# A change to a kernel

A Trainium2 kernel in raw Bass. Each change is traced through the code before it is run; then its result is given, and at the end why.

## The inputs

The reference program's inputs, by name, type and shape:

~~~text
L0_attn_x: float32 [4, 1024, 128]
L0_attn_w_q: float32 [128, 1024]
L0_attn_w_k: float32 [128, 1024]
L0_attn_w_v: float32 [128, 1024]
L0_attn_w_proj: float32 [1024, 128]
L0_attn_b_proj: float32 [128]
L0_attn_ln_gamma: float32 [128]
L0_attn_ln_beta: float32 [128]
L0_ffn_gate_w: float32 [32, 128]
L0_ffn_gate_bias: float32 [32]
L0_ffn_w_gate: float32 [32, 64, 128]
L0_ffn_w_up: float32 [32, 64, 128]
L0_ffn_w_down: float32 [32, 128, 64]
L0_ffn_sh_gate: float32 [128, 128]
L0_ffn_sh_up: float32 [128, 128]
L0_ffn_sh_down: float32 [128, 128]
L1_attn_W_qkv: float32 [128, 384]
L1_attn_b_qkv: float32 [384]
L1_attn_W_out: float32 [128, 128]
L1_attn_b_out: float32 [128]
L1_ffn_Wg: float32 [128, 8]
L1_ffn_bg: float32 [8]
L1_ffn_W1: float32 [8, 128, 512]
L1_ffn_b1: float32 [8, 512]
L1_ffn_W2: float32 [8, 512, 128]
L1_ffn_b2: float32 [8, 128]
L1_ffn_gamma: float32 [128]
L1_ffn_beta: float32 [128]
L2_attn_A_real: float32 [128]
L2_attn_A_imag: float32 [128]
L2_attn_B_real: float32 [128]
L2_attn_B_imag: float32 [128]
L2_attn_C_real: float32 [128]
L2_attn_C_imag: float32 [128]
L2_attn_D: float32 [128]
L2_ffn_w_router: float32 [128, 8]
L2_ffn_b_router: float32 [8]
L2_ffn_w1: float32 [8, 128, 512]
L2_ffn_b1: float32 [8, 512]
L2_ffn_w2: float32 [8, 512, 128]
L2_ffn_b2: float32 [8, 128]
L3_attn_Wq: float32 [128, 256]
L3_attn_bq: float32 [256]
L3_attn_Wk: float32 [128, 256]
L3_attn_bk: float32 [256]
L3_attn_Wv: float32 [128, 256]
L3_attn_bv: float32 [256]
L3_attn_Wg: float32 [128, 256]
L3_attn_bg: float32 [256]
L3_attn_Wo: float32 [256, 128]
L3_attn_bo: float32 [128]
L3_ffn_index_b: int32 [256]
L3_ffn_index_t: int32 [256]
L3_ffn_sw1: float32 [64, 128]
L3_ffn_sb1: float32 [64]
L3_ffn_sw2: float32 [64, 128]
L3_ffn_sb2: float32 [64]
L3_ffn_sw3: float32 [128, 64]
L3_ffn_sb3: float32 [128]
L3_ffn_s_ln_g: float32 [64]
L3_ffn_s_ln_b: float32 [64]
L3_ffn_sg_w: float32 [1, 128]
L3_ffn_sg_b: float32 [1]
L3_ffn_eg_w: float32 [8, 128]
L3_ffn_eg_b: float32 [8]
L3_ffn_exp_bias: float32 [8]
L3_ffn_ew1: float32 [8, 64, 128]
L3_ffn_eb1: float32 [8, 64]
L3_ffn_ew2: float32 [8, 64, 128]
L3_ffn_eb2: float32 [8, 64]
L3_ffn_ew3: float32 [8, 128, 64]
L3_ffn_eb3: float32 [8, 128]
L3_ffn_sel_ln_g: float32 [64]
L3_ffn_sel_ln_b: float32 [64]
~~~

## The kernel

This version passes the check below. Parts that the changes do not touch are left out, as marked.

~~~python
import concourse.bass as bass
from concourse import mybir
from contextlib import ExitStack
F32 = mybir.dt.float32
F16 = mybir.dt.float16
BF16 = mybir.dt.bfloat16
I32 = mybir.dt.int32
U32 = mybir.dt.uint32
ALU = mybir.AluOpType
ACT = mybir.ActivationFunctionType
AX = mybir.AxisListType
P = 128
D = 128
BATCH, SEQ = 4, 1024
TOK = BATCH * SEQ
NT = TOK // P
CH = 512
NCH = TOK // CH
TPC = CH // P
DMA = 16
# ... lines 21 to 24 left out
    def __init__(self, nc, name):
        self.nc, self.name, self.stack, self.sems = nc, name, ExitStack(), []
# ... lines 27 to 33 left out
    def sb(self, name, shape, dt=F32):
        return self.stack.enter_context(self.nc.sbuf_tensor(f"{self.name}_{name}", shape, dt))
    def ps(self, name, shape, dt=F32):
        return self.stack.enter_context(self.nc.psum_tensor(f"{self.name}_{name}", shape, dt))
    def sem(self, name):
        self.sems.append(self.nc.alloc_semaphore(f"{self.name}_{name}"))
        return self.sems[-1]
# ... lines 41 to 43 left out
    def __init__(self, eng, sem):
        self.eng, self.sem, self.n = eng, sem, 0
    def __call__(self, ins, base=0):
# ... lines 47 to 55 left out
        cleared, made = st.sem("cleared"), st.sem("made")
        block = st.block()
        @block.gpsimd
        def _(pool):
            nc.gpsimd.memset(ident[:], 0.0).then_inc(cleared, 1)
            pool.wait_ge(cleared, 1)
            nc.gpsimd.affine_select(out=ident[:], in_=ident[:], compare_op=ALU.not_equal, fill=1.0, base=0,
                                    pattern=[[-1, P]], channel_multiplier=1).then_inc(made, 1)
            pool.wait_ge(made, 1)
class FirstNorm:
    NG = 4
    GT = NT // NG
    def __init__(self, st, nc, ident, x_d, x, xn, xnT, turns):
        self.nc, self.ident, self.x_d, self.x, self.xn, self.xnT, self.turns = nc, ident, x_d, x, xn, xnT, turns
        self.stats, self.moments = st.sb("stats", [P, NT, 6]), st.sb("moments", [P, NT, 2])
        self.var, self.std, self.rstd, self.shift = (st.sb(n, [P, NT]) for n in ("norm_var", "norm_std", "norm_rstd", "norm_shift"))
        self.loaded = [st.sem(f"x_in{g}") for g in range(self.NG)]
        self.step, self.var_ready, self.std_ready, self.xn_ready, self.scale_ready, self.turned, self.evacuated = (
            st.sem(n) for n in ("norm_step", "var_ready", "std_ready", "xn_ready", "scale_ready", "x_turned", "x_evacuated"))
# ... lines 75 to 78 left out
    def load(self, sp):
        for g in range(self.NG):
            sp.dma_start(self.x[:, self.own(g), :], rows(self.x_d)[:, self.own(g), :]).then_inc(self.loaded[g], DMA)
    def begin(self, dve):
        self.dve, self.link = dve, Chain(dve, self.step)
    def statistics(self, g):
        V, c = self.nc.vector, self.own(g)
# ... lines 86 to 94 left out
        V, c = self.nc.vector, self.own(g)
        self.dve.wait_ge(self.std_ready, g + 1)
        self.link(V.reciprocal(self.rstd[:, c], self.std[:, c]))
        V.scalar_tensor_tensor(out=self.shift[:, c].unsqueeze(2), in0=self.moments[:, c, 0:1], scalar=-1.0, in1=self.rstd[:, c].unsqueeze(2),
                               op0=ALU.mult, op1=ALU.mult).then_inc(self.scale_ready, 1)
    def normalise_first(self):
        V = self.nc.vector
# ... lines 102 to 115 left out
    def turn(self, pe, g):
        pe.wait_ge(self.xn_ready, g + 1)
        if g >= 2:
            pe.wait_ge(self.evacuated, g - 1)
        for n, t in enumerate(self.tiles(g)):
            last = self.nc.tensor.transpose(self.turns[g % 2][:, n * P:(n + 1) * P], self.xn[:, t, :], self.ident[:])
        last.then_inc(self.turned, 1)
# ... lines 123 to 161 left out
        half_max, ones = st.sb("half_max", [P, heads, KT, 2]), st.sb("ones", [P, 32])
# ... lines 163 to 171 left out
        small = st.ps("small", [P, CH])
# ... lines 173 to 182 left out
        block = st.block()
# ... lines 184 to 191 left out
        def inputs():
            tokens = [(xnT[:, b * SEQ:(b + 1) * SEQ], [x[:, b * SEQ:(b + 1) * SEQ] for x in x_all], X_SCALE) for b in range(BATCH)]
            return tokens[:1] + [(w_in[:, n, :], [part[:, n, :] for part in w_all], W_SCALE) for n in range(3)] + tokens[1:]
# ... lines 195 to 522 left out
            def turn(i, c, any_before):
                dve.wait_ge(merged, NC * i + c + 1)
                if any_before:
                    dve.wait_ge(shift_out, DMA * BLOCKS * (NC * (i - 1) + c + 1))
                V.transpose(nmaxT[:, c, :], nmax[:, c, :]).then_inc(max_ready, 1)
# ... lines 528 to 592 left out
class NarrowInputs:
    HEADS, R, HG, PAIR = 16, 8, 4, 2
    NP, COL, NG, ROWS = HG // PAIR, P // HG, HEADS // HG, P // PAIR
    Q_PARTS, K_PARTS = (0, 0, 1, 1, 0, 2), (0, 1, 0, 1, 2, 0)
    KT = SEQ // P
    LOADS = 2 * len(Q_PARTS) * PAIR
    FIRST_STORES = 2 * 3 + NG
    STORES = FIRST_STORES
    def __init__(self, ctx, nc, q_d, k_d, v_d):
        self.nc, self.q_d, self.k_d, self.v_d = nc, q_d, k_d, v_d
        sb = lambda name, shape, dt: ctx.enter_context(nc.sbuf_tensor(f"narrow_{name}", shape, dt))
        self.qe, self.ke = (sb(n, [P, 2, self.NP, SEQ], BF16) for n in ("qe", "ke"))
        self.v = sb("v", [P, 2, self.KT, self.HG, self.COL], F32)
        self.late, self.late_v = [sb(f"late{n}", [P, 2, SEQ], BF16) for n in range(3)], sb("late_v", [P, self.KT, D], F32)
        sem = lambda name: nc.alloc_semaphore(f"narrow_{name}")
        self.loaded, self.v_loaded = ([sem(f"{n}{s}") for s in range(2)] for n in ("loaded", "v_loaded"))
        self.filled, self.first_stored, self.stored = sem("filled"), sem("first_stored"), sem("inputs_stored")
# ... lines 610 to 616 left out
    def load(self, sp, i, slot):
        b, g, count = i // self.NG, i % self.NG, self.HG * self.R
        for dst, src, order in ((self.qe, self.q_d, self.Q_PARTS), (self.ke, self.k_d, self.K_PARTS)):
            for blk, part in enumerate(order):
                parts = src[part][bass.ds(g * count, count), bass.ds(b * SEQ, SEQ)].rearrange("(m n r) t -> n r m t", n=self.PAIR, r=self.R)
                for n in range(self.PAIR):
                    row = n * self.ROWS + blk * self.R
                    sp.dma_start(dst[row:row + self.R, slot, :, :], parts[n]).then_inc(self.loaded[slot], DMA)
    def store_late(self, sp):
        cols, width = slice(TOK - SEQ, TOK), self.HG * self.R
        for j, dst in enumerate((self.q_d, self.k_d)):
# ... lines 628 to 638 left out
def narrow_attention_stage(nc, inputs, o_d, l_d, max_d, owner_d, attention, beside):
    R, HG, PAIR, NP, COL, NG, KT = (inputs.R, inputs.HG, inputs.PAIR, inputs.NP, inputs.COL, inputs.NG, inputs.KT)
    STACK = len(inputs.Q_PARTS) * R
    ROWS = inputs.ROWS
# ... lines 643 to 658 left out
    with Stage(nc, "attn1") as st:
        qe, ke, v, loaded, v_loaded, LOADS = inputs.qe, inputs.ke, inputs.v, inputs.loaded, inputs.v_loaded, inputs.LOADS
# ... lines 661 to 672 left out
        peeked, maxed, merged, max_ready, scored, exped, weighed, read_out = (
            st.sem(n) for n in ("peeked", "maxed", "merged", "max_ready", "scored", "exped", "weighed", "read_out"))
        block = st.block()
        SHIFTS = PAIR
        STORES = 2 * HG
        BLOCKS = P // BLK
# ... lines 679 to 739 left out
        def _(pool):
            for c in range(NQ):
                nc.gpsimd.memset(nmax[:, c, :], 0.0).then_inc(cleared, 1)
            for half in range(NQ):
                nc.gpsimd.memset(out[:, half, 0:1], 0.0).then_inc(stored[half], 1)
            def hold(n):
                pool.wait_ge(scored, U * (n // SENDS) + LEAD + n % SENDS * (U - LEAD) // SENDS)
            job.run(pool, nc, hold)
# ... lines 748 to 855 left out
def broadcast_rows(vec, n=P):
    return vec.partition_broadcast(n)
def output_projection(nc, name, o_d, sums_d, scale, w, bias, residual, s, beside=None):
    KH = o_d.shape[0] // P
    with Stage(nc, name) as st:
# ... lines 861 to 869 left out
        projected, summed, biased = st.sem("projected"), st.sem("summed"), st.sem("biased")
        block = st.block()
# ... lines 872 to 878 left out
        def _(pool):
            if job:
                job.run(pool, nc)
        @block.sync
        def _(sp):
            if job:
                job.load(sp)
            sp.dma_start(wt[:], w.rearrange("(k p) d -> p k d", p=P)).then_inc(consts, DMA)
            sp.dma_start(bias_b[:], broadcast_rows(bias)).then_inc(consts, DMA)
            def load(i, slot, first):
                if not first:
                    sp.wait_ge(projected, i - 1)
                sp.dma_start(o[:, slot, :, :], o_d.rearrange("(k p) t -> p k t", p=P)[:, :, bass.ds(i * CH, CH)]
                             ).then_inc(o_loaded[slot], DMA)
                if sums_d is not None:
                    sp.dma_start(sums[:, slot, :, :], sums_d.rearrange("(k p) t -> p k t", p=P)[:, :, bass.ds(i * CH, CH)]
                                 ).then_inc(o_loaded[slot], DMA)
            iterations(sp, load)
# ... lines 897 to 937 left out
def project_and_route_stage(nc, ident, o_d, w, bias, s, xnT, router, router_bias, beside, gated):
# ... lines 939 to 941 left out
    with Stage(nc, "out0") as st:
# ... lines 943 to 945 left out
        wr, wT = st.sb("wr", [E, D]), st.sb("wT", [P, E])
# ... lines 947 to 952 left out
        before = st.sb("before", [P, 8, 8])
# ... lines 954 to 957 left out
        turned_w = st.ps("turned_w", [P, E])
        turned = st.ps("turned", [E, 2, TURN * P])
        job = beside(st)
        consts, projected, biased, summed = (st.sem(n) for n in ("consts", "projected", "biased", "summed"))
        o_loaded = [st.sem(f"o_loaded{n}") for n in range(2)]
        names = ("router_in", "made", "w_turned", "w_ready", "logits", "route_step", "scored", "share_ready", "share_turned", "share_copied", "share_out")
        (router_in, made, w_turned, w_ready, logits, route_step, scored, share_ready, share_turned, share_copied, share_out) = (st.sem(n) for n in names)
        gated_in = st.sem("gated_in")
        block = st.block()
# ... lines 967 to 988 left out
        def _(pool):
            nc.gpsimd.memset(before[:], 1.0).then_inc(made, 1)
            pool.wait_ge(made, 1)
            nc.gpsimd.affine_select(out=before[:], in_=before[:], compare_op=ALU.is_ge, fill=0.0, base=-1,
                                    pattern=[[1, 8], [-1, 8]], channel_multiplier=0).then_inc(made, 1)
            job.square(pool, nc)
# ... lines 995 to 1024 left out
        def _(act):
            job.root(act, nc)
            act.wait_ge(logits, 1)
            nc.scalar.activation(score[:], lg[:], ACT.Sigmoid).then_inc(scored, 1)
            for n in range(NT // TURN):
                act.wait_ge(share_turned, n + 1)
                nc.scalar.activation(share[:, n * TURN * P:(n + 1) * TURN * P], turned[:, n % 2, :], ACT.Copy).then_inc(share_copied, 1)
        @block.vector
        def _(dve):
# ... lines 1034 to 1112 left out
            take(6)
            for k in range(8, job.LOG):
# ... lines 1115 to 1121 stand in the diff
    norm = s_norm or f_norm
    picks = not f_turned and f_d.shape[0] == 2 * TOK
    last_stage = x_out is not None
    with Stage(nc, name) as st:
        f = None if f_turned else st.sb("f", [P, NT, D])
# ... lines 1127 to 1131 left out
        ftp = st.ps("ftp", [P, 2, GT, D]) if f_turned else None
        tp = st.ps("tp", [P, 2, GT * P])
        consts, dve_step, f_tp = st.sem("consts"), st.sem("dve_step"), st.sem("f_tp")
        loaded = [st.sem(f"loaded{g}") for g in range(NG)]
        var_in, std_in, factors_in, normed_in, ready_in = (st.sem(f"{n}_in") for n in ("var", "std", "factors", "normed", "ready"))
# ... lines 1137 to 1142 stand in the diff
        @block.sync
        def _(sp):
            for g in range(NG):
                for j, dst in enumerate((f, f2) if picks else () if f_turned else (f,)):
                    sp.dma_start(dst[:, grp(g), :], rows(f_d[j * TOK:(j + 1) * TOK, :])[:, grp(g), :]).then_inc(loaded[g], DMA)
# ... lines 1148 to 1153 stand in the diff
                    sp.dma_start(rows(x_out)[:, grp(g), :], x[:, grp(g), :]).then_inc(stored, DMA)
                elif xn_d is not None:
                    sp.wait_ge(xn_ready, g + 1)
# ... lines 1157 to 1162 stand in the diff
            link = Chain(dve, dve_step)
            def statistics(n, src, eps, ready):
                for t in range(GT):
                    last = V.bn_stats(stats[:, n, t, :], src[:, t, :])
# ... lines 1167 to 1233 left out
        def _(pe):
            def turn_f(g):
                if g >= 2:
                    pe.wait_ge(gated, g - 1)
                for t in range(GT):
                    last = nc.tensor.transpose(ftp[:, g % 2, t, :], f_d[:, (g * GT + t) * P:(g * GT + t + 1) * P], ident[:])
                last.then_inc(f_tp, 1)
            if f_turned:
                for g in range(2):
                    turn_f(g)
# ... lines 1244 to 1249 stand in the diff
                        pe.wait_ge(evacuated, g - 1)
# ... lines 1251 to 1256 stand in the diff
                act.wait_ge(var_in, g + 1)
                nc.scalar.activation(std[:, 0, :], var[:, 0, :], ACT.Sqrt).then_inc(std_in, 1)
# ... lines 1259 to 1263 left out
            def silu(g):
                if f_turned:
# ... lines 1266 to 1284 left out
            def evacuate(g):
                act.wait_ge(turned, g + 1)
                nc.scalar.activation(xnT[:, g * GT * P:(g + 1) * GT * P], tp[:, g % 2, :], ACT.Copy).then_inc(evacuated, 1)
# ... lines 1288 to 1290 left out
            for g in range(NG):
# ... lines 1292 to 1297 left out
                if not last_stage:
# ... lines 1299 to 1306 stand in the diff
    def __init__(self, ctx, nc, weights, share_d):
        self.HT = 17
        self.nc, self.weights, self.share_d = nc, weights, share_d
        self.raw = ctx.enter_context(nc.sbuf_tensor("gated_raw", [P, 3, self.HT, P], F32))
        self.powers = ctx.enter_context(nc.sbuf_tensor("gated_powers", [P, SsmPowers.KEPT, SEQ], F32))
        self.stored = nc.alloc_semaphore("powers_stored")
    def load(self, sp, loaded):
        w_gate, w_up, w_down, sh_gate, sh_up, sh_down = self.weights
        for n, (src, sh) in enumerate(((w_gate, sh_gate), (w_up, sh_up), (w_down, sh_down))):
            own = self.raw[:, n, 0:self.HT - 1, :]
            if n < 2:
                sp.dma_start(own, src.rearrange("(k e) i h -> (e i) k h", e=2)).then_inc(loaded, DMA)
# ... lines 1319 to 1321 left out
def gated_experts_stage(nc, ident, xnT, gated, fT):
# ... lines 1323 to 1333 left out
    with Stage(nc, "experts0") as st:
# ... lines 1335 to 1346 left out
        first_up, second_up, w_turned, w_high, w_split, x_high, x_split = (
            st.sem(n) for n in ("first_up", "second_up", "w_turned", "w_high", "w_split", "x_high", "x_split"))
        block = st.block()
# ... lines 1350 to 1354 left out
        def piece(n):
# ... lines 1356 to 1372 left out
        def _(pe):
# ... lines 1374 to 1384 left out
            def product(out, ws, cols, xs, own, start, stop):
# ... lines 1386 to 1488 left out
class ExpertWeights:
    LOADS, OTHERS = 1, 2
    UNROLL = 4
    def __init__(self, ctx, nc, name, weights_d, blocks):
        self.weights_d, self.blocks = weights_d, blocks
        E, _, F = weights_d[0].shape
        sb = lambda n, shape, dt=F32: ctx.enter_context(nc.sbuf_tensor(f"{name}_{n}", shape, dt))
        self.w1, self.w2, self.b2 = sb("w1", [P, self.UNROLL, F]), sb("w2", [P, E * F]), sb("b2", [P, E * D])
        self.raw_b1, self.expert = sb("raw_b1", [E * F // P, P]), sb("expert", [1, blocks], I32)
        self.x = sb("x", [P, self.UNROLL, ROW])
    def load(self, sp, loaded):
        w2_d = self.weights_d[2]
        sp.dma_start(self.w2[:].rearrange("p (k d) -> p k d", d=D), w2_d.rearrange("e (k p) d -> p (e k) d", p=P)).then_inc(loaded, DMA)
# ... lines 1502 to 1520 left out
class RowScatter:
    def __init__(self, st, held, send_d, share_d, xs_d, weights, blank_d=None):
        self.held, self.send_d, self.share_d, self.xs_d, self.weights, self.blank_d = held, send_d, share_d, xs_d, weights, blank_d
# ... lines 1524 to 1526 left out
        self.loaded, self.sent, self.weights_in = st.sem("send_loaded"), st.sem("sent"), st.sem("weights_in")
# ... lines 1528 to 1532 left out
    def load(self, sp):
        sp.dma_start(self.send[:], self.send_d[:]).then_inc(self.loaded, DMA)
        sp.dma_start(self.share[:], self.share_d[:]).then_inc(self.loaded, DMA)
# ... lines 1536 to 1552 left out
    def copy(self, nc):
        nc.scalar.activation(self.rows[:, :, 0:D], self.held[:], ACT.Copy).then_inc(self.copied, 1)
# ... lines 1555 to 1580 left out
    def __init__(self, ctx, nc, o_d, sums_d, inv_d, scale, w, bias, s):
        self.nc, self.o_d, self.sums_d, self.inv_d, self.scale, self.w, self.bias, self.s = nc, o_d, sums_d, inv_d, scale, w, bias, s
        self.heads = sums_d.shape[0]
        assert TOK == P // self.heads * CH
        sb = lambda n, shape: ctx.enter_context(nc.sbuf_tensor(f"project_{n}", shape, F32))
        self.o, self.wt, self.bias_b = sb("o", [P, TOK]), sb("wt", [P, D]), sb("bias", [P, D])
        self.EARLY_STORES = 2 * NarrowInputs.HG * (BATCH - 1) * NarrowInputs.NG
    def within(self, st):
        self.inv, self.sums = st.sb("attn_inv", [P, NCH, CH]), st.sb("attn_sums", [P, CH])
        self.sums_in, self.inv_out, self.o_in, self.inverted, self.scaled, self.divided, self.projected, self.summed = (
            st.sem(n) for n in ("sums_in", "inv_out", "o_in", "inverted", "scaled", "divided", "proj_done", "proj_summed"))
        self.inv_in = [st.sem(f"inv_in{n}") for n in range(NCH)]
        return self
# ... lines 1594 to 1602 left out
    def load(self, sp):
        own = slice(TOK - SEQ, TOK)
        sp.dma_start(self.sums[:], self.pieces(self.sums_d)).then_inc(self.sums_in, DMA)
        sp.dma_start(self.o[:, own], self.o_d[:, own]).then_inc(self.o_in, DMA)
# ... lines 1607 to 1615 left out
        V = self.nc.vector
# ... lines 1617 to 1638 left out
def sorted_experts_stage(nc, name, ident, xs_d, weights, y_d, job=None):
    E = 8
    F = 4 * D
    FT = F // P
# ... lines 1643 to 1662 left out
        loaded, w1_in = ([st.sem(f"{n}{u}") for u in range(UNROLL)] for n in ("loaded", "w1_in"))
        if job:
            job.within(st)
        block = st.block()
# ... lines 1667 to 1830 left out
def column(vec):
    return vec.rearrange("(p a) -> p a", a=1)
# ... lines 1833 to 1849 left out
        score, shifted, mask, hot, weight, rank, place, place2 = (
            st.sb(n, full) for n in ("score", "shifted", "mask", "hot", "weight", "rank", "place", "place2"))
        pair, pair2 = st.sb("pair", four), st.sb("pair2", four)
        before = st.sb("before", [P, E, E])
        earlier, ones = st.sb("earlier", [P, P]), st.sb("ones", [P, P])
# ... lines 1855 to 1862 left out
        ps = st.ps("ps", [P, SLOTS, CH])
# ... lines 1864 to 1866 left out
        w_in, consts, filled, high, rested, middle, low, v_ready, stored = (st.sem(n) for n in names)
        names = ("router_in", "built", "zero_made", "zeroed", "logits", "shifted_ready", "exped", "route_step", "mask_ready", "counted",
                 "maps_ready", "maps_stored")
        (router_in, built, zero_made, zeroed, logits, shifted_ready, exped, route_step, mask_ready, counted, maps_ready, maps_stored) = (
            st.sem(n) for n in names)
        block = st.block()
        def part(n, j, start, width):
            return parts[n][:, j, start:start + width] if start < EARLY else later.late[n][:, j, start - EARLY:start - EARLY + width]
# ... lines 1875 to 2117 left out
    def __init__(self, st, A_r, A_i, B_r, B_i, C_r, C_i, kept_d, kept, stored):
        self.vecs, self.kept_d, self.kept, self.stored = (A_r, A_i, B_r, B_i, C_r, C_i), kept_d, kept, stored
        self.par, self.cols = st.sb("par", [P, 6]), st.sb("cols", [P, 13])
        self.turns, self.turn_tmp = st.sb("turns", [P, 3, self.LOG]), st.sb("turn_tmp", [P, 3])
        self.tmp, self.tmp2 = st.sb("tmp", [P, SEQ]), st.sb("tmp2", [P, SEQ])
        self.par_in, self.step, self.squared, self.rooted, self.finished = (
            st.sem(n) for n in ("par_in", "step", "squared", "rooted", "finished"))
        self.based, self.turn_step, self.turned, self.doubled = (st.sem(n) for n in ("based", "turn_step", "turned", "doubled"))
    def load(self, sp):
        for n, vec in enumerate(self.vecs):
            sp.dma_start(self.par[:, n:n + 1], column(vec)).then_inc(self.par_in, DMA)
# ... lines 2129 to 2138 left out
        self.dve, self.V, self.link = dve, nc.vector, Chain(dve, self.step)
        V, link = self.V, self.link
# ... lines 2141 to 2189 left out
        last = self.V.tensor_tensor(self.sn, self.sn, self.t, ALU.mult)
# ... lines 2191 to 2195 left out
    def turn(self, part, k):
        return self.turns[:, part, k:k + 1]
    def square(self, pool, nc):
        G, link = nc.gpsimd, Chain(pool, self.turn_step)
# ... lines 2200 to 2219 left out
        V, link, n = self.V, self.link, 1 << k
# ... lines 2221 to 2225 left out
        link(V.scalar_tensor_tensor(out=Er[:, n:2 * n], in0=Ei[:, 0:n], scalar=nsn, in1=tmp[:, 0:n], op0=ALU.mult, op1=ALU.add))
        last = V.scalar_tensor_tensor(out=Ei[:, n:2 * n], in0=Er[:, 0:n], scalar=sn, in1=tmp2[:, 0:n], op0=ALU.mult, op1=ALU.add)
# ... lines 2228 to 2233 left out
        V, link, tmp, tmp2 = self.V, self.link, self.tmp, self.tmp2
        Er, Ei, Wr, Wi = (self.kept[:, n, :] for n in range(4))
        link(V.tensor_scalar(tmp[:], Er, self.wr, None, ALU.mult))
        link(V.scalar_tensor_tensor(out=Wr, in0=Ei, scalar=self.nwi, in1=tmp[:], op0=ALU.mult, op1=ALU.add))
        link(V.tensor_scalar(tmp2[:], Ei, self.wr, None, ALU.mult))
        V.scalar_tensor_tensor(out=Wi, in0=Er, scalar=self.wi, in1=tmp2[:], op0=ALU.mult, op1=ALU.add).then_inc(self.finished, 1)
def combine_and_send_stage(nc, ident, x, s, f_d, f_norm, xnT, w, bias, blocks, xs_d, weights, powers_d, skip):
    NG = 4
    GT = NT // NG
# ... lines 2243 to 2247 left out
    wide = [P, GT, D]
# ... lines 2249 to 2257 left out
        score, shifted, mask, weight, keep, rank, place = (
            st.sb(n, each) for n in ("score", "shifted", "mask", "weight", "keep", "rank", "place"))
# ... lines 2260 to 2583 left out
class RoutedInputs:
    LOADS = 13
    def __init__(self, ctx, nc, index_b, index_t, sg_w, sg_b, eg_w, eg_b, exp_bias, ew1, eb1, ew2, eb2, ew3, eb3, ln_g, ln_b):
        sb = lambda n, shape, dt=F32: ctx.enter_context(nc.sbuf_tensor(f"chosen_{n}", shape, dt))
        self.M, E, H = index_b.shape[0] // P, 8, 64
        M, F, FT = self.M, E * H, E * H // P
# ... lines 2590 to 2605 left out
    def load(self, sp, index_in, inputs_in):
        for m in range(self.M):
            for dst, src in ((self.ib, self.index_b), (self.it, self.index_t)):
                sp.dma_start(dst[:, m:m + 1], column(src[m * P:(m + 1) * P])).then_inc(index_in, DMA)
        for dst, src in self.pairs:
            sp.dma_start(dst, src).then_inc(inputs_in, DMA)
    def number(self, V, link, row_ready):
# ... lines 2613 to 2615 left out
            link(V.tensor_tensor(f[:], f[:], self.neg[:], ALU.add))
        link(V.scalar_tensor_tensor(out=self.fb[:], in0=self.fb[:], scalar=float(SEQ), in1=self.ft[:], op0=ALU.mult, op1=ALU.add))
# ... lines 2618 to 2654 stand in the diff
        pmix = st.ps("pmix", [P, HALF, BATCH * P])
# ... lines 2656 to 2668 stand in the diff
        uses = lambda n: PIECES + FILLS * n
        x_b = xnT[:].rearrange("d (b t) -> d b t", b=BATCH)
        KV, SUM, GATE = 1, 5, 7
        bank_of = lambda base, at: piece[:, (base + at) % 2, :]
        @block.sync
        def _(sp):
# ... lines 2675 to 2684 stand in the diff
                own = slice(g * TPC, (g + 1) * TPC)
                sp.wait_ge(y_copied, g + 1)
                sp.dma_start(rows(f_d)[:, own, :], y[:, own, :]).then_inc(stored, DMA)
            sp.wait_ge(stored, DMA * NCH)
# ... lines 2689 to 2707 stand in the diff
            pool.wait_ge(gathered, DMA * chosen.M)
        @block.tensor
        def _(pe):
            mm = nc.tensor.matmul
            def project(n, p, at, base):
                bank = bank_of(base, at)
                if base + at >= 2:
                    pe.wait_ge(emptied, base + at - 1)
# ... lines 2716 to 2742 left out
            def body(n, first, final):
# ... lines 2744 to 2772 left out
                if not final:
                    for m in range(2):
# ... lines 2775 to 2779 left out
                        last.then_inc(filled, 1)
# ... lines 2781 to 2787 left out
                if first:
                    pe.wait_ge(out_in, 2 * DMA)
                pe.wait_ge(m_copied, n + 1)
                for b in range(BATCH):
# ... lines 2792 to 2817 stand in the diff
            project_group(NCH - 1)
        @block.scalar
        def _(act):
            def take_kT(n, base):
                act.wait_ge(filled, base + 1)
                nc.scalar.activation(kT[:, n % 2, :], bank_of(base, 0), ACT.Copy).then_inc(emptied, 1)
            def sigmoid(n):
                act.wait_ge(emptied, uses(n))
                nc.scalar.activation(gate[:, n % 2, :, :], gate[:, n % 2, :, :], ACT.Sigmoid).then_inc(sig_done, 1)
            def squash(g):
                act.wait_ge(biased, g + 1)
                nc.scalar.activation(a[:, g % 2, :, :], full[:, g % 2, :, 0:H], ACT.Sigmoid).then_inc(squashed, 1)
# ... lines 2830 to 2839 left out
            def body(n, first, final):
# ... lines 2841 to 2848 left out
                nc.scalar.activation(prob[:], sc[:], ACT.Exp).then_inc(exped, 1)
# ... lines 2850 to 2857 left out
                nc.scalar.activation(mixedT[:].rearrange("p h t -> p (h t)"), pmix[:].rearrange("p h t -> p (h t)"), ACT.Copy
                                     ).then_inc(m_copied, 1)
# ... lines 2860 to 2876 stand in the diff
            keep_group(NCH - 1)
        @block.vector
        def _(dve):
            V = nc.vector
            wide = [P, BATCH, P]
            four = [P, TPC, H]
            link = Chain(dve, step)
            def take_kv(n, b, at, base):
                dve.wait_ge(filled, base + at + 1)
                if b == 0:
                    dve.wait_ge(emptied, base + at)
# ... lines 2888 to 2911 left out
            def body(n, first, final):
# ... lines 2913 to 2936 left out
                if not final:
                    for m in range(2):
                        dve.wait_ge(filled, uses(n) + SUM + m + 1)
                        own = state[:, 2 * m:2 * m + 2, :]
                        V.tensor_tensor(own, bank_of(uses(n), SUM + m).rearrange("p (b e) -> p b e", b=2), own, ALU.add).then_inc(emptied, 1)
                    for j in range(2):
                        take_gate(n + 1, j, GATE + j, uses(n))
                normalise(n)
# ... lines 2945 to 2964 stand in the diff
                if n == 0:
                    dve.wait_ge(index_in, 2 * chosen.M * DMA)
                    chosen.number(V, link, row_ready)
def routed_ffn_stage(nc, ident, f_d, chosen):
    M = chosen.M
    E, H = 8, 64
    F = E * H
    FT = F // P
    with Stage(nc, "routed") as st:
        x, raw, gr, gbias, xbias, b12, b3, gamma, beta = (chosen.x, chosen.raw, chosen.gr, chosen.gbias, chosen.xbias, chosen.b12, chosen.b3,
# ... lines 2975 to 2978 left out
        w3 = st.sb("w3", [P, FT, D])
        gw, ones = st.sb("gw", [P, E + 1]), st.sb("ones", [1, P])
# ... lines 2981 to 2988 left out
        zT, hotT = st.sb("zT", [P, M, FT, P]), st.sb("hotT", [E, M, P])
        turn = st.ps("turn", [P, 2, CH])
# ... lines 2991 to 3000 left out
        def _(pool):
# ... lines 3002 to 3004 left out
            nc.gpsimd.affine_select(out=before[:], in_=before[:], compare_op=ALU.is_ge, fill=0.0, base=-1,
                                    pattern=[[1, E], [-1, E]], channel_multiplier=0).then_inc(made, 1)
# ... lines 3007 to 3013 left out
        def _(pe):
            mm = nc.tensor.matmul
            T = nc.tensor.transpose
# ... lines 3017 to 3055 left out
        def _(act):
            copy = lambda o, i: nc.scalar.activation(o, i, ACT.Copy).then_inc(copied, 1)
# ... lines 3058 to 3075 left out
        def _(dve):
# ... lines 3077 to 3103 left out
            wide, me = [P, M * E, H], lambda t: t[:].rearrange("p m e h -> p (m e) h")
# ... lines 3105 to 3124 left out
def recurrent_block_kernel(nc, a, out):
    def scratch(name, shape, dt=F32):
        return nc.dram_tensor(name, shape, dt).ap()
    def inputs(prefix, names):
        return [a[prefix + n] for n in names.split()]
    xn = scratch("xn", [TOK, D])
    f = scratch("f", [TOK, D])
    BLOCKS = 2 * TOK // P + 8
    sorted_x, picked = scratch("sorted_x", [BLOCKS * P, ROW]), [scratch(f"picked{n}", [2 * TOK, D]) for n in range(2)]
    send = scratch("send", [P, 2, NT], I32)
    pick_weight, owner = scratch("pick_weight", [P, 2, NT]), scratch("owner", [1, BLOCKS], I32)
    with ExitStack() as ctx:
        ident = ctx.enter_context(nc.sbuf_tensor("identity", [P, P], F32))
        xnT = ctx.enter_context(nc.sbuf_tensor("xnT", [P, TOK], F32))
# ... lines 3139 to 3157 left out
        with ExitStack() as held:
# ... lines 3159 to 3162 left out
            attention = DividedProjection(held, nc, o1, sums1, scratch("inv1", [16, TOK]), D ** -0.5, a["L1_attn_W_out"],
                                          a["L1_attn_b_out"], s)
            narrow_attention_stage(nc, first, o1, sums1, scratch("max1", [2, 2, 16, P], BF16), owner, attention,
                                   lambda st: RowScatter(st, s, send, pick_weight, sorted_x, weights, picked[1]))
            sorted_experts(1, weights, attention)
        ROOM = 5 * TOK // 4 // P
        with ExitStack() as held:
            weights = ExpertWeights(held, nc, "experts2", inputs("L2_ffn_", "w1 b1 w2 b2"), ROOM)
            combine_and_send_stage(nc, ident, x, s, picked[0], (a["L1_ffn_gamma"], a["L1_ffn_beta"], 1e-5), xnT,
# ... lines 3172 to 3183 stand in the diff
    import numpy as _np
    import concourse.bacc as _bacc
# ... lines 3186 to 3189 left out
    for name, value in inputs.items():
# ... lines 3191 to 3196 left out
~~~

## The check

Each version is built for the chip and then run in the instruction-level simulator with its race detector on. The run must end, and the outputs must be finite and agree with the reference within bounds. A version can fail by a data race, a semaphore race, a deadlock, NaN or inf, wrong values, a read of memory that it has not written, or a refusal by the build. The simulator fills memory that was never written with NaN and refuses most reads of bytes that still belong to an earlier tile.

## Change 1, to the kernel above

~~~diff
--- before.py
+++ after.py
@@ -1115,7 +1115,7 @@
                 job.double(dve, k)
             job.weigh()
             take(7)
-def combine_stage(nc, name, ident, x, s, s_norm, f_d, f_turned, f_norm, x_out, xn_d, xnT):
+def combine_stage(nc, name, ident, x, s, s_norm, f_d, f_turned, f_norm, x_out, xn_d, xnT, linear=None):
     NG = 4
     GT = NT // NG
     wide = [P, GT, D]
@@ -1137,6 +1137,8 @@
         var_x, std_x, factors_x, xn_ready = (st.sem(n) for n in ("var_x", "std_x", "factors_x", "xn_ready"))
         summed, gated, x_ready = (st.sem(n) for n in ("summed", "gated", "x_ready"))
         turned, evacuated, stored = (st.sem(n) for n in ("turned", "evacuated", "stored"))
+        if linear:
+            linear.within(st)
         block = st.block()
         grp = lambda g: slice(g * GT, (g + 1) * GT)
         into = lambda g: (s if s_norm else f)[:, grp(g), :]
@@ -1148,6 +1150,8 @@
                 if g == 0 and norm:
                     for t, v in zip((gamma, beta), norm[:2]):
                         sp.dma_start(t[:], broadcast_rows(v)).then_inc(consts, DMA)
+            if linear:
+                linear.load(sp)
             for g in range(NG):
                 if last_stage:
                     sp.wait_ge(x_ready, g + 1)
@@ -1157,6 +1161,16 @@
                     sp.dma_start(rows(xn_d)[:, grp(g), :], s[:, grp(g), :]).then_inc(stored, DMA)
             if last_stage or xn_d is not None:
                 sp.wait_ge(stored, DMA * NG)
+        if linear:
+            @block.gpsimd
+            def _(pool):
+                linear.fold(pool)
+                for g in range(NG):
+                    pool.wait_ge(evacuated, g + 1)
+                    if g:
+                        pool.wait_ge(linear.ones, g)
+                    nc.gpsimd.memset(xnT[0:1, g * GT * P:(g + 1) * GT * P], 1.0).then_inc(linear.ones, 1)
+                pool.wait_ge(linear.ones, NG)
         @block.vector
         def _(dve):
             V = nc.vector
@@ -1244,6 +1258,8 @@
             for g in range(NG):
                 if f_turned and g + 2 < NG:
                     turn_f(g + 2)
+                if linear and g == NG - 1:
+                    linear.turn(pe, ident)
                 if not last_stage:
                     pe.wait_ge(xn_ready, g + 1)
                     if g >= 2:
@@ -1251,6 +1267,8 @@
                     for t in range(GT):
                         last = nc.tensor.transpose(tp[:, g % 2, t * P:(t + 1) * P], s[:, g * GT + t, :], ident[:])
                     last.then_inc(turned, 1)
+            if linear:
+                linear.join(pe)
         @block.scalar
         def _(act):
             def first_norm(g):
@@ -1299,8 +1317,84 @@
                     if g:
                         evacuate(g - 1)
                     norm_x(g)
+            if linear:
+                linear.copy(act)
             if not last_stage:
                 evacuate(NG - 1)
+            if linear:
+                linear.copy_joined(act)
+class LinearInputs:
+    DH, H, LOADS = 256, 64, 20
+    def __init__(self, ctx, nc, Wq, bq, Wk, bk, Wv, bv, Wg, bg, sw1, sb1, sw2, sb2, sw3, sb3, ln_g, ln_b):
+        sb = lambda n, shape: ctx.enter_context(nc.sbuf_tensor(f"linear_{n}", shape, F32))
+        self.nc, DH, H = nc, self.DH, self.H
+        self.w = sb("w", [P, 4 * DH])
+        self.w12, self.w3, self.affine, self.zT = sb("w12", [P, 2 * H]), sb("w3", [H + 1, D]), sb("affine", [H, 2]), sb("zT", [H + 1, CH])
+        self.mask, self.state = sb("mask", [P, BATCH, P]), sb("state", [P, BATCH, DH])
+        self.weights, self.biases = (Wq, Wk, Wv, Wg), (bq, bk, bv, bg)
+        self.inner = (sw1, sb1, sw2, sb2, sw3, sb3, ln_g, ln_b)
+    def within(self, st):
+        DH, H = self.DH, self.H
+        self.w_first, self.b_row, self.wT = st.sb("w_first", [P, 4 * DH]), st.sb("b_row", [1, 4 * DH]), st.sb("wT", [P, 4, P])
+        self.raw12, self.raw3, self.b12 = st.sb("raw12", [P, D]), st.sb("raw3", [P, H]), st.sb("b12", [P, 1])
+        self.folded = st.sb("folded", [P, D])
+        self.wide, self.small, self.product = st.ps("wide", [P, 4, P]), st.ps("small", [P, 2, P]), st.ps("product", [P, P])
+        names = ("loaded", "made", "shifted", "all_folded", "all_turned", "all_copied", "joined", "ones")
+        self.loaded, self.made, self.shifted, self.all_folded, self.all_turned, self.all_copied, self.joined, self.ones = (st.sem(f"linear_{n}") for n in names)
+    def load(self, sp):
+        DH, H = self.DH, self.H
+        sw1, sb1, sw2, sb2, sw3, sb3, ln_g, ln_b = self.inner
+        row = lambda v: v.rearrange("(a n) -> a n", a=1)
+        part = lambda t, n: t[:, n * DH:(n + 1) * DH]
+        pairs = [(part(self.w, n), v) for n, v in enumerate(self.weights)]
+        pairs += [(part(self.w_first, n), broadcast_rows(v[0:1, :].rearrange("a n -> (a n)"))) for n, v in enumerate(self.weights)]
+        pairs += [(part(self.b_row, n), row(v)) for n, v in enumerate(self.biases)]
+        pairs += [(self.raw12[0:H, :], sw1), (self.raw12[H:2 * H, :], sw2), (self.raw3[:], sw3), (self.b12[0:H, :], column(sb1)),
+                  (self.b12[H:2 * H, :], column(sb2)), (self.affine[:, 0:1], column(ln_g)), (self.affine[:, 1:2], column(ln_b)),
+                  (self.w3[H:H + 1, :], row(sb3))]
+        for dst, src in pairs:
+            sp.dma_start(dst, src).then_inc(self.loaded, DMA)
+    def fold(self, pool):
+        G = self.nc.gpsimd
+        G.memset(self.zT[self.H:self.H + 1, :], 1.0).then_inc(self.made, 1)
+        pool.wait_ge(self.made, 1)
+        G.memset(self.state[:], 0.0).then_inc(self.made, 1)
+        pool.wait_ge(self.made, 2)
+        G.memset(self.mask[:], 0.0).then_inc(self.made, 1)
+        pool.wait_ge(self.made, 3)
+        G.affine_select(out=self.mask[:], in_=self.mask[:], compare_op=ALU.is_ge, fill=-1e30, base=0, pattern=[[0, BATCH], [-1, P]],
+                        channel_multiplier=1).then_inc(self.made, 1)
+        pool.wait_ge(self.made, 4)
+        pool.wait_ge(self.loaded, self.LOADS * DMA)
+        G.tensor_tensor(self.w[:], self.w[:], self.w_first[:], ALU.subtract).then_inc(self.shifted, 1)
+        pool.wait_ge(self.shifted, 1)
+        G.tensor_tensor(self.folded[:], self.raw12[:], self.raw12[:, 0:1].to_broadcast([P, D]), ALU.subtract).then_inc(self.shifted, 1)
+        pool.wait_ge(self.shifted, 2)
+        G.tensor_copy(self.w[0:1, :], self.b_row[:]).then_inc(self.all_folded, 1)
+        pool.wait_ge(self.all_folded, 1)
+        G.tensor_copy(self.folded[:, 0:1], self.b12[:]).then_inc(self.all_folded, 1)
+        pool.wait_ge(self.all_folded, 2)
+    def turn(self, pe, ident):
+        T, H = self.nc.tensor, self.H
+        pe.wait_ge(self.all_folded, 2)
+        for n in range(4):
+            T.transpose(self.wide[:, n, :], self.w[:, n * P:(n + 1) * P], ident[:])
+        T.transpose(self.small[:, 0, :], self.folded[:], ident[:])
+        T.transpose(self.small[0:H, 1, :], self.raw3[:], ident[:]).then_inc(self.all_turned, 1)
+    def copy(self, act):
+        S, H = self.nc.scalar, self.H
+        act.wait_ge(self.all_turned, 1)
+        S.activation(self.wT[:], self.wide[:], ACT.Copy).then_inc(self.all_copied, 1)
+        S.activation(self.w12[:], self.small[:, 0, :], ACT.Copy)
+        S.activation(self.w3[0:H, :], self.small[0:H, 1, :], ACT.Copy)
+    def join(self, pe):
+        pe.wait_ge(self.all_copied, 1)
+        for h in range(2):
+            last = self.nc.tensor.matmul(self.product[:], self.wT[:, 2 + h, :], self.wT[:, h, :], start=(h == 0), stop=(h == 1))
+        last.then_inc(self.joined, 1)
+    def copy_joined(self, act):
+        act.wait_ge(self.joined, 1)
+        self.nc.scalar.activation(self.w[:, self.DH + P:2 * self.DH], self.product[:], ACT.Copy)
 class GatedInputs:
     LOADS = 6
     NSEL = 16
@@ -2618,37 +2712,29 @@
         V.tensor_copy(self.row[:], self.fb[:]).then_inc(row_ready, 1)
     def at(self, m):
         return bass.IndirectOffsetOnAxis(ap=self.row[:, m:m + 1].bitcast(U32), axis=0)
-def linear_and_shared_stage(nc, ident, xnT, Wq, bq, Wk, bk, Wv, bv, Wg, bg, Wo, bo, s, sw1, sb1, sw2, sb2, sw3, sb3, ln_g, ln_b, f_d, chosen, xn_d):
+def linear_and_shared_stage(nc, ident, xnT, linear, Wo, bo, s, f_d, chosen, xn_d):
     DH = 256
     HALF = DH // P
     NCHUNK = SEQ // P
     PIECES = 7
     FILLS = PIECES + 2
     H = 64
-    WHO = range(4)
     KV_COLS = slice(DH + P, 3 * DH)
     A_COLS, G_COLS = slice(DH + P, 2 * DH), slice(3 * DH, 4 * DH)
     with Stage(nc, "linattn") as st:
-        w, w_first, b_row = st.sb("w", [P, 4 * DH]), st.sb("w_first", [P, 4 * DH]), st.sb("b_row", [1, 4 * DH])
-        wT, wo, bo_b = st.sb("wT", [P, 2 * HALF, P]), st.sb("wo", [P, HALF, D]), st.sb("bo_b", [P, D])
-        mask = st.sb("mask", [P, BATCH, P])
+        w, w12, w3, affine, zT, mask, state = linear.w, linear.w12, linear.w3, linear.affine, linear.zT, linear.mask, linear.state
+        wo, bo_b = st.sb("wo", [P, HALF, D]), st.sb("bo_b", [P, D])
         kT = st.sb("kT", [P, 2, BATCH * P])
         kv = st.sb("kv", [P, 2, BATCH, P + DH])
         gate = st.sb("gate", [P, 2, BATCH, DH])
         sc, prob, probT = (st.sb(n, [P, BATCH, P]) for n in ("sc", "prob", "probT"))
         nmax, total = st.sb("nmax", [P, BATCH]), st.sb("total", [P, BATCH])
-        state = st.sb("state", [P, BATCH, DH])
         mixed = st.sb("mixed", [P, BATCH, DH])
         mixedT = st.sb("mixedT", [P, HALF, BATCH * P])
-        raw12, raw3 = st.sb("raw12", [P, D]), st.sb("raw3", [P, H])
-        w12, w3 = st.sb("w12", [P, 2 * H]), st.sb("w3", [H + 1, D])
-        b12, b12_first = st.sb("b12", [P, 1]), st.sb("b12_first", [P, 1])
-        affine = st.sb("affine", [H, 2])
         full = st.sb("full", [P, 2, TPC, 2 * H])
         a, z = (st.sb(n, [P, 2, TPC, H]) for n in ("a", "z"))
         sq = st.sb("sq", [P, TPC, H])
         mean, var, std = (st.sb(n, [P, TPC]) for n in ("mean", "var", "std"))
-        zT = st.sb("zT", [H + 1, CH])
         y = st.sb("y", [P, NT, D])
         piece = st.ps("piece", [P, 2, CH])
         pout = st.ps("pout", [P, BATCH, DH])
@@ -2656,13 +2742,13 @@
         pscore, pturn = (pmix[:, h, :].rearrange("p (b t) -> p b t", b=BATCH) for h in range(HALF))
         hid = st.ps("hid", [P, TPC, 2 * H])
         late = st.ps("late", [P, TPC, P])
-        names = ("weights_in", "folded", "inner_folded", "turned_w", "turned_copied", "joined", "joined_copied", "row_made", "out_in", "made", "filled", "emptied", "scored", "shifted", "exped", "step", "p_ready", "p_turned",
+        names = ("out_in", "filled", "emptied", "scored", "shifted", "exped", "step", "p_ready", "p_turned",
                  "p_copied", "crossed", "sig_done", "gated", "m_turned", "m_copied", "out_ready", "out_copied")
-        (weights_in, folded, inner_folded, turned_w, turned_copied, joined, joined_copied, row_made, out_in, made, filled, emptied, scored, shifted, exped, step, p_ready, p_turned, p_copied, crossed,
+        (out_in, filled, emptied, scored, shifted, exped, step, p_ready, p_turned, p_copied, crossed,
          sig_done, gated, m_turned, m_copied, out_ready, out_copied) = (st.sem(n) for n in names)
-        names = ("raw_in", "bias_in", "ones_made", "w_turned", "w_copied", "hidden", "biased", "squashed", "var_ready", "std_ready",
+        names = ("hidden", "biased", "squashed", "var_ready", "std_ready",
                  "z_ready", "z_turned", "z_copied", "y_ready", "y_copied", "stored")
-        (raw_in, bias_in, ones_made, w_turned, w_copied, hidden, biased, squashed, var_ready, std_ready, z_ready, z_turned, z_copied,
+        (hidden, biased, squashed, var_ready, std_ready, z_ready, z_turned, z_copied,
          y_ready, y_copied, stored) = (st.sem(n) for n in names)
         index_in, inputs_in, row_ready, gathered = (st.sem(n) for n in ("index_in", "inputs_in", "row_ready", "gathered"))
         block = st.block()
@@ -2675,10 +2761,6 @@
             def load(ready, *pairs):
                 for dst, src in pairs:
                     sp.dma_start(dst, src).then_inc(ready, DMA)
-            part = lambda t, n: t[:, n * DH:(n + 1) * DH]
-            load(weights_in, *((part(w, n), v) for n, v in enumerate((Wq, Wk, Wv, Wg))))
-            load(weights_in, *((part(w_first, n), broadcast_rows(v[0:1, :].rearrange("a n -> (a n)"))) for n, v in enumerate((Wq, Wk, Wv, Wg))))
-            load(weights_in, *((part(b_row, n), v.rearrange("(a n) -> a n", a=1)) for n, v in enumerate((bq, bk, bv, bg))))
             load(out_in, (wo[:], Wo.rearrange("(h p) d -> p h d", p=P)), (bo_b[:], broadcast_rows(bo)))
             chosen.load(sp, index_in, inputs_in)
             for g in range(NCH):
@@ -2689,19 +2771,6 @@
             sp.wait_ge(inputs_in, DMA * chosen.LOADS)
         @block.gpsimd
         def _(pool):
-            for dst, src in ((raw12[0:H, :], sw1), (raw12[H:2 * H, :], sw2), (raw3[:], sw3)):
-                pool.dma_start(dst, src).then_inc(raw_in, DMA)
-            nc.gpsimd.memset(xnT[0:1, :], 1.0).then_inc(row_made, 1)
-            nc.gpsimd.memset(zT[H:H + 1, :], 1.0).then_inc(ones_made, 1)
-            pool.wait_ge(ones_made, 1)
-            nc.gpsimd.memset(state[:], 0.0).then_inc(made, 1)
-            nc.gpsimd.memset(mask[:], 0.0).then_inc(made, 1)
-            for dst, src in ((b12[0:H, :], column(sb1)), (b12[H:2 * H, :], column(sb2)), (affine[:, 0:1], column(ln_g)),
-                             (affine[:, 1:2], column(ln_b)), (w3[H:H + 1, :], sb3.rearrange("(a n) -> a n", a=1))):
-                pool.dma_start(dst, src).then_inc(bias_in, DMA)
-            pool.wait_ge(made, 2)
-            nc.gpsimd.affine_select(out=mask[:], in_=mask[:], compare_op=ALU.is_ge, fill=-1e30, base=0,
-                                    pattern=[[0, BATCH], [-1, P]], channel_multiplier=1).then_inc(made, 1)
             pool.wait_ge(row_ready, 1)
             for m in range(chosen.M):
                 pool.indirect_dma_start(out=chosen.x[:, m, :], out_offset=None, in_=xn_d[:, :], in_offset=chosen.at(m)).then_inc(gathered, DMA)
@@ -2792,26 +2861,9 @@
                     for h in range(HALF):
                         last = mm(pturn[:, b, :], mixedT[:, h, b * P:(b + 1) * P], wo[:, h, :], start=(h == 0), stop=(h == HALF - 1))
                 last.then_inc(out_ready, 1)
-            pe.wait_ge(inner_folded, 1)
-            nc.tensor.transpose(late[:, 0, :], raw12[:], ident[:]).then_inc(w_turned, 1)
-            nc.tensor.transpose(late[0:H, 1, :], raw3[:], ident[:]).then_inc(w_turned, 1)
-            pe.wait_ge(folded, 1)
-            for n in range(2 * HALF):
-                last = nc.tensor.transpose(piece[:, 0, n * P:(n + 1) * P], w[:, n * P:(n + 1) * P], ident[:])
-            last.then_inc(turned_w, 1)
-            pe.wait_ge(turned_copied, 1)
-            for h in range(HALF):
-                last = mm(piece[:, 1, 0:P], wT[:, HALF + h, :], wT[:, h, :], start=(h == 0), stop=(h == HALF - 1))
-            last.then_inc(joined, 1)
-            pe.wait_ge(row_made, 1)
-            pe.wait_ge(w_copied, 2)
             hide(0)
-            pe.wait_ge(joined_copied, 1)
             for p in range(PIECES):
                 project(0, p, p, 0)
-            pe.wait_ge(made, 3)
-            pe.wait_ge(bias_in, 5 * DMA)
-            pe.wait_ge(ones_made, 1)
             for n in range(NCHUNK):
                 body(n, n == 0, n == NCHUNK - 1)
             turn_group(NCH - 1)
@@ -2860,17 +2912,9 @@
                 if not final:
                     sigmoid(n + 1)
                     squash(n + 1)
-            act.wait_ge(w_turned, 2)
-            nc.scalar.activation(w12[:], late[:, 0, :], ACT.Copy).then_inc(w_copied, 1)
-            nc.scalar.activation(w3[0:H, :], late[0:H, 1, :], ACT.Copy).then_inc(w_copied, 1)
-            act.wait_ge(turned_w, 1)
-            nc.scalar.activation(wT[:].rearrange("p n d -> p (n d)"), piece[:, 0, :], ACT.Copy).then_inc(turned_copied, 1)
-            act.wait_ge(joined, 1)
-            nc.scalar.activation(w[:, A_COLS], piece[:, 1, 0:P], ACT.Copy).then_inc(joined_copied, 1)
             take_kT(0, 0)
             squash(0)
             sigmoid(0)
-            act.wait_ge(bias_in, 5 * DMA)
             for n in range(NCHUNK):
                 body(n, n == 0, n == NCHUNK - 1)
             copy_group(NCH - 1)
@@ -2945,20 +2989,11 @@
                 dve.wait_ge(out_ready, n + 1)
                 own = s[:].rearrange("p (b n) d -> p b n d", b=BATCH)[:, :, n, :]
                 V.tensor_tensor(own, pturn, bo_b[:].unsqueeze(1).to_broadcast([P, BATCH, D]), ALU.add).then_inc(out_copied, 1)
-            dve.wait_ge(weights_in, 3 * len(WHO) * DMA)
-            link(V.tensor_tensor(w[:], w[:], w_first[:], ALU.subtract))
-            V.tensor_copy(w[0:1, :], b_row[:]).then_inc(folded, 1)
-            dve.wait_ge(raw_in, 3 * DMA)
-            dve.wait_ge(bias_in, 5 * DMA)
-            link(V.tensor_copy(b12_first[:], raw12[:, 0:1]))
-            link(V.tensor_scalar(raw12[:], raw12[:], b12_first[:], None, ALU.subtract))
-            V.tensor_copy(raw12[:, 0:1], b12[:]).then_inc(inner_folded, 1)
             add_bias(0)
             for b in range(BATCH):
                 take_kv(0, b, KV + b, 0)
             for j in range(2):
                 take_gate(0, j, 5 + j, 0)
-            dve.wait_ge(made, 3)
             dve.wait_ge(out_in, 2 * DMA)
             for n in range(NCHUNK):
                 body(n, n == 0, n == NCHUNK - 1)
@@ -3172,12 +3207,13 @@
                                    *inputs("L2_ffn_", "w_router b_router"), ROOM, sorted_x[0:ROOM * P, :], weights, powers,
                                    a["L2_attn_D"])
             sorted_experts(2, weights)
-        combine_stage(nc, "mix2", ident, x, s, None, picked[1], False, None, None, xn, xnT)
         with ExitStack() as held:
+            linear = LinearInputs(held, nc, *inputs("L3_attn_", "Wq bq Wk bk Wv bv Wg bg"),
+                                  *inputs("L3_ffn_", "sw1 sb1 sw2 sb2 sw3 sb3 s_ln_g s_ln_b"))
+            combine_stage(nc, "mix2", ident, x, s, None, picked[1], False, None, None, xn, xnT, linear=linear)
             chosen = RoutedInputs(held, nc, *inputs(
                 "L3_ffn_", "index_b index_t sg_w sg_b eg_w eg_b exp_bias ew1 eb1 ew2 eb2 ew3 eb3 sel_ln_g sel_ln_b"))
-            linear_and_shared_stage(nc, ident, xnT, *inputs("L3_attn_", "Wq bq Wk bk Wv bv Wg bg Wo bo"), s,
-                                    *inputs("L3_ffn_", "sw1 sb1 sw2 sb2 sw3 sb3 s_ln_g s_ln_b"), f, chosen, xn)
+            linear_and_shared_stage(nc, ident, xnT, linear, *inputs("L3_attn_", "Wo bo"), s, f, chosen, xn)
             routed_ffn_stage(nc, ident, f, chosen)
         combine_stage(nc, "mix3", ident, x, s, None, f, False, None, out.rearrange("b t d -> (b t) d"), None, None)
 def kernel(**inputs):
~~~

### Trace

**Step 1. The diff, hunk by hunk.**
- `combine_stage` gains `linear=None`. With it set, `linear.within(st)` adds SBUF scratch, three PSUM tensors and eight semaphores.
- sync issues `linear.load(sp)` after the group loads.
- A new gpsimd body runs `fold`, then memsets `xnT[0:1, ...]` per group.
- tensor runs `linear.turn` at g = 3 and `linear.join` after the loop. scalar runs `linear.copy` before `evacuate(3)` and `copy_joined` after it.
- New class `LinearInputs` holds w, w12, w3, affine, zT, mask and state.
- `linear_and_shared_stage` loses its weight preparation, with its buffers, semaphores and waits.
- The kernel body holds `linear` around mix2, linattn, routed and mix3's predecessor stages.

**Step 2. Load count.** `pairs` has 4 weights, 4 first rows and 4 biases. The last list adds sw1, sw2, sw3, sb1, sb2, ln_g, ln_b and sb3, which is 8. The total is 20, and `LOADS` is 20. Only `pool.wait_ge(self.loaded, self.LOADS * DMA)` waits on it, for 320, the full sum. No intermediate value is used, so the Trainium skill's warning in "DMA: Bandwidth & Descriptors" about DMAs sharing a semaphore does not bite.

**Step 3. The fold on gpsimd.** `made` goes 1, 2, 3, 4 with a wait after each instruction, so `affine_select` reads a finished mask. `w - w_first` gives shifted = 1 and is waited for. `folded = raw12 - raw12[:, 0:1]` writes a separate buffer, so the broadcast column is not overwritten while it is read; shifted = 2. Then `w[0:1, :]` takes b_row (all_folded 1, waited), and `folded[:, 0:1]` takes b12 (2, waited). Each wait covers the Q7 cores, which program order would not. All operands are fp32 SBUF, legal for this engine. Shapes: w and w_first are [128, 1024], b_row is [1, 1024], folded is [128, 128].

**Step 4. Are the old values reproduced?** The removed lines subtracted column 0 through `b12_first`, then wrote b12 into column 0. The new ones compute the same. The weight fold is the same subtraction followed by the bias row. The `-1e30` mask has the same pattern `[[0, BATCH], [-1, P]]`. The values agree.

**Step 5. Turning on tensor.** `pe.wait_ge(self.all_folded, 2)` implies the shifts and all 20 loads, raw3 included, because gpsimd passed those waits first. Transposes n = 0..3 read w columns 0..511 into `wide`, 2 KiB in all. Then folded goes to `small[:, 0, :]` and raw3 [128, 64] goes to `small[0:64, 1, :]`. Only the last increments all_turned. Matmuls complete in program order, so 1 covers all six. Nothing accumulates here, so repeated clears of a bank's written bits do no harm.

**Step 6. The copies and the join.** scalar waits for all_turned 1, copies `wide` to wT with an increment, then copies `small` to w12 and w3[0:64]. `join` waits for all_copied 1, so wT is ready. It writes `product` while scalar may still read `small`. Could those two share a bank? `small` is 1 KiB and `product` 512 B, so a tight packing would put both in one bank, and the PSUM page calls a tensor write against a scalar read of one bank and quadrant an error. The allocator's padding is not printed. In the passing code `turned_w` [P, E] is allocated directly before `turned` [E, 2, TURN * P]. A tightly packed offset there would be awkward for bank-limited outputs, which points to whole-bank placement but does not prove it. This stays as a residual risk.

**Step 7. PSUM total.** GT = 8, so `tp` is [128, 2, 1024] fp32, 8 KiB or four banks. `ftp` is None because f_turned is False. wide, small and product take one bank each if padded, giving seven of eight.

**Step 8. The join's result.** `product = wT[:, 2+h].T @ wT[:, h]`, h = 0 with start and h = 1 with stop, matches the removed `HALF + h` with HALF = 2. `copy_joined` writes w columns 384..511, equal to A_COLS. The transposes that read those columns finished before all_turned, and gpsimd's writes finished before all_folded. The overwrite is ordered.

**Step 9. Cycle check.** tensor at g = 3 waits for gpsimd's fold, which waits only for loads. sync issues those before its `xn_ready` waits. scalar at g = 3 performs evacuate(2), needing turned 3, already issued by tensor at g = 2. Then norm_x(3), then copy, needing all_turned. tensor next waits for xn_ready 4 and evacuated 2, and issues turned 4. scalar runs evacuate(3); tensor's join needs all_copied 1, already given; copy_joined follows. There is no cycle.

**Step 10. Row of ones.** For g = 0 gpsimd waits for evacuated 1, then writes xnT[0, 0:1024]. For g = 1 it waits for evacuated 2 and ones 1. For g = 3 it waits for evacuated 4 and ones 3, and finally ones 4. scalar evacuates groups in order, each into its own columns, so no copy overwrites a one. No printed mix2 line reads xnT.

**Step 11. What linattn now relies on.** It reads w12, w3, zT's last row, mask, state, affine and w with no wait inside. The w12, w3 and A_COLS copies carry no increment; the boundary between blocks orders them. The stage's exit is left out. The passing code already hands xnT across this way: nothing printed in `combine_stage` waits for evacuated 4, yet linattn's projections read it. Whether that boundary also covers instructions with no increment depends on its draining the engine, which is not printed. The removed waits `made`, `bias_in`, `ones_made`, `joined_copied` and `w_copied` all guarded work that has moved before the boundary. gpsimd's work and the loads are waited for explicitly at its end.

**Step 12. First uses in linattn.** `piece` banks 0 and 1 and `late` no longer carry weights, so `project` at 0 and 1 needs no `emptied`; at 2 it waits for emptied 1. The Chain counts its own steps, so removing two links shifts no printed constant. Hidden lines that might name a removed semaphore cannot be checked.

**Step 13. Space.** Held buffers add 4096+512+512+8+2048+2048+4096 = 13320 B. Scratch in mix2 adds about 11.5 KB beside f and f2 at 16 KiB each and x, s and xnT at 16 KiB each. That is far below 208 KiB as far as printed. linattn shrinks. routed gains 13 KB; its total cannot be formed.

**Step 14. Weighing.** No printed line shows a certain fault. The riskiest access is `join` writing `product` while scalar reads `small`, safe if each PSUM tensor has its own bank; a data race would be the failure otherwise. The next riskiest is the late write of `w[:, 384:512]`, closed by `act.wait_ge(self.joined, 1)` and the block boundary. The forecast is a pass.

Verdict before the run: it passes the check (chance of passing: 82 in 100).

### Result

The version passed the check.

## Why change 1 passed

A near version failed with a data race:

~~~text
PsumBankConflict: PSUM bank conflict (core 0): PE WRITE(mix2_small) and the earlier Activation READ(mix2_small) both use PSUM bank 5, partitions 0-31, and nothing orders them: the earlier instruction is Activation instruction #3028 and engine PE is only synchronized with Activation instructions through #3026.
Prior Instruction I-21909 : ACT Activation out=[dt.float32@linear_w3_set:[[128, 64], [1, 128]]] in=[dt.float32@mix2_small_set+128:[[384, 64], [1, 128]], 0, 1, 0] func=ActivationFunctionType.Copy 
[cut]
~~~

From that version to this one:

~~~diff
--- before.py
+++ after.py
@@ -1339,5 +1339,5 @@
         self.raw12, self.raw3, self.b12 = st.sb("raw12", [P, D]), st.sb("raw3", [P, H]), st.sb("b12", [P, 1])
         self.folded = st.sb("folded", [P, D])
-        self.wide, self.small = st.ps("wide", [P, 4, P]), st.ps("small", [P, 3, P])
+        self.wide, self.small, self.product = st.ps("wide", [P, 4, P]), st.ps("small", [P, 2, P]), st.ps("product", [P, P])
         names = ("loaded", "made", "shifted", "all_folded", "all_turned", "all_copied", "joined", "ones")
         self.loaded, self.made, self.shifted, self.all_folded, self.all_turned, self.all_copied, self.joined, self.ones = (st.sem(f"linear_{n}") for n in names)
@@ -1391,9 +1391,9 @@
         pe.wait_ge(self.all_copied, 1)
         for h in range(2):
-            last = self.nc.tensor.matmul(self.small[:, 2, :], self.wT[:, 2 + h, :], self.wT[:, h, :], start=(h == 0), stop=(h == 1))
+            last = self.nc.tensor.matmul(self.product[:], self.wT[:, 2 + h, :], self.wT[:, h, :], start=(h == 0), stop=(h == 1))
         last.then_inc(self.joined, 1)
     def copy_joined(self, act):
         act.wait_ge(self.joined, 1)
-        self.nc.scalar.activation(self.w[:, self.DH + P:2 * self.DH], self.small[:, 2, :], ACT.Copy)
+        self.nc.scalar.activation(self.w[:, self.DH + P:2 * self.DH], self.product[:], ACT.Copy)
 class GatedInputs:
     LOADS = 6
~~~

The place most likely to break is `join`. It waits only for `all_copied` 1, which the copy `S.activation(self.wT[:], self.wide[:], ACT.Copy)` sends. The two copies after it, into w12 and w3, read `small` and carry no increment, so the first matmul of `join` can run while scalar still reads `small`.

The near version wrote the product to `self.small[:, 2, :]`. Its message names that pair: the PE write of `mix2_small` against Activation #3028, the copy into `linear_w3`, in bank 5, with PE synchronised only through #3026. By the order of `copy`, #3026 is likely the wT copy. The columns differ, but the bank does not.

The deciding rule is in the Trainium skill's "PSUM — Partial Sum Buffer" and in the message: accesses by two engines must be ordered per bank and quadrant, not per address.

Here `st.ps("product", [P, P])` gives the product its own tensor. With `tp` in four banks and `wide`, `small` and `product` in one each, seven of eight banks are used; bank 5 for `small` fits that layout. The copies of `small` remain unordered with `join` but touch another bank. `act.wait_ge(self.joined, 1)` orders the last copy after both matmuls.

The trace in hindsight. The forecast was right. Step 6 decided it: it found the write of `product` beside the reads of `small` and named the bank rule. It left the placement open, resting on a guess about allocator padding drawn from `turned_w` and `turned`; the clean run, beside the near version's bank 5, settles that `product` lies in another bank.

Step 12 miscounts: the diff removes three `link(...)` calls from linattn's vector body (the subtraction on `w`, the copy into `b12_first` and the subtraction on `raw12`), not two. Its conclusion does not depend on the number. These recounts hold: 20 loads make 320, the held buffers 13320 B, seven banks.

Step 11 rested on the left-out stage exit for the w12, w3 and `w[:, 384:512]` copies, which carry no increment. The simulator accepted that hand-over; the chip was not run. Step 12 left hidden uses of removed names open; the build found none.

To carry over. When one semaphore increment sits on the first of several PSUM copies, check that the work it releases on another engine writes no bank the later copies still read, even at other columns. Slices of a one-bank tensor share that bank.
